# A change to a kernel

A Trainium2 kernel in raw Bass. Each change is traced through the code before it is run; then its result is given, and at the end why.

## The inputs

The reference program's inputs, by name, type and shape:

~~~text
x: float32 [8, 256, 256]
ctx_1024: float32 [8, 256, 256]
mask_SxS_bc0: bool [256, 256]
mask_BxSxS2_if1: int32 [8, 256, 256]
L0_xattn_Wq: float32 [256, 256]
L0_xattn_bq: float32 [256]
L0_xattn_Wk: float32 [256, 256]
L0_xattn_bk: float32 [256]
L0_xattn_Wv: float32 [256, 256]
L0_xattn_bv: float32 [256]
L0_xattn_gamma: float32 [256]
L0_xattn_beta: float32 [256]
L0_ffn_gate_w: float32 [8, 256]
L0_ffn_experts_gate_up: float32 [8, 704, 256]
L0_ffn_experts_down: float32 [8, 256, 352]
L0_ffn_shared_gate_w: float32 [704, 256]
L0_ffn_shared_up_w: float32 [704, 256]
L0_ffn_shared_down_w: float32 [256, 704]
L0_ffn_shared_expert_gate_w: float32 [1, 256]
L1_xattn_Wq: float32 [256, 256]
L1_xattn_Wk: float32 [256, 256]
L1_xattn_Wv: float32 [256, 256]
L1_xattn_hist_W: float32 [256, 512]
L1_xattn_hist_b: float32 [512]
L1_xattn_hist_ln_g: float32 [512]
L1_xattn_hist_ln_b: float32 [512]
L1_xattn_ctx_W1: float32 [512, 128]
L1_xattn_ctx_b1: float32 [128]
L1_xattn_ctx_W2: float32 [128, 1]
L1_xattn_ctx_b2: float32 [1]
L1_xattn_kg_W1: float32 [512, 256]
L1_xattn_kg_b1: float32 [256]
L1_xattn_kg_ln_g: float32 [256]
L1_xattn_kg_ln_b: float32 [256]
L1_xattn_kg_W2: float32 [256, 144]
L1_xattn_kg_b2: float32 [144]
L1_xattn_proj_W: float32 [256, 256]
L1_xattn_proj_b: float32 [256]
L1_ffn_Wg: float32 [256, 8]
L1_ffn_bg: float32 [8]
L1_ffn_W1: float32 [8, 256, 1024]
L1_ffn_b1: float32 [8, 1024]
L1_ffn_W2: float32 [8, 1024, 256]
L1_ffn_b2: float32 [8, 256]
L2_xattn_Wq: float32 [256, 256]
L2_xattn_bq: float32 [256]
L2_xattn_Wk: float32 [256, 256]
L2_xattn_bk: float32 [256]
L2_xattn_Wv: float32 [256, 256]
L2_xattn_bv: float32 [256]
L2_ffn_router_w0: float32 [256, 32]
L2_ffn_wg0: float32 [32, 256, 128]
L2_ffn_wu0: float32 [32, 256, 128]
L2_ffn_wd0: float32 [32, 128, 256]
L2_ffn_router_w1: float32 [256, 32]
L2_ffn_wg1: float32 [32, 256, 128]
L2_ffn_wu1: float32 [32, 256, 128]
L2_ffn_wd1: float32 [32, 128, 256]
L3_xattn_Wq: float32 [256, 256]
L3_xattn_bq: float32 [256]
L3_xattn_Wk: float32 [256, 256]
L3_xattn_bk: float32 [256]
L3_xattn_Wv: float32 [256, 256]
L3_xattn_bv: float32 [256]
L3_xattn_Wo: float32 [256, 256]
L3_xattn_bo: float32 [256]
L3_ffn_w_router: float32 [256, 32]
L3_ffn_w_gate: float32 [32, 256, 256]
L3_ffn_w_up: float32 [32, 256, 256]
L3_ffn_w_down: float32 [32, 256, 256]
~~~

## The kernel

This version passes the check below. Parts that the changes do not touch are left out, as marked.

~~~python
from contextlib import ExitStack
import concourse.bass as bass
from concourse import mybir
F32 = mybir.dt.float32
BF16 = mybir.dt.bfloat16
I32 = mybir.dt.int32
U32 = mybir.dt.uint32
U8 = mybir.dt.uint8
ALU = mybir.AluOpType
ACT = mybir.ActivationFunctionType
X = mybir.AxisListType.X
P = 128
B, SEQ, D = 8, 256, 256
TILES = B * SEQ // P
DC = D // P
QC = SEQ // P
HEADS, HD = 16, 16
# ... lines 18 to 22 left out
MOST_TILES = 64
YB = 4
class Steps:
    def __init__(self, engine, semaphore):
        self.engine, self.semaphore, self.n = engine, semaphore, 0
# ... lines 28 to 31 left out
class Core:
    def __init__(self, nc, whole):
        self.nc, self.whole = nc, whole
    def keep(self, name, shape, dtype=F32):
        return self.whole.enter_context(self.nc.sbuf_tensor(name, shape, dtype))
class Stage:
    def __init__(self, core, name):
        self.core, self.name, self.nc = core, name, core.nc
        self.stack = ExitStack()
        self.sems = []
# ... lines 42 to 48 left out
    def sb(self, name, shape, dtype=F32):
        return self.stack.enter_context(self.nc.sbuf_tensor(f"{self.name}_{name}", shape, dtype))
    def psum(self, name, shape, dtype=F32):
        return self.stack.enter_context(self.nc.psum_tensor(f"{self.name}_{name}", shape, dtype))
    def sem(self, name):
        self.sems.append(self.nc.alloc_semaphore(f"{self.name}_{name}"))
        return self.sems[-1]
    def block(self):
        return self.stack.enter_context(self.nc.Block())
def dyn(index, size=P):
    return bass.ds(index * size, size)
class RowNorm:
    def __init__(self, s, name, src, xn, xnT, ident, eps, group, ps_t, router=None, ps_l=None):
        self.src, self.xn, self.xnT, self.ident, self.eps = src, xn, xnT, ident, eps
        self.group, self.ps_t, self.router, self.ps_l = group, ps_t, router, ps_l
        self.st, self.mv = s.sb(f"{name}_st", [P, TILES, 6]), s.sb(f"{name}_mv", [P, TILES, 2])
        self.std, self.rstd, self.shift = (s.sb(f"{name}_{n}", [P, TILES]) for n in ("std", "rstd", "shift"))
        self.measured, self.aggregated, self.std_ready, self.inverted, self.scaled = (
            s.sem(f"{name}_{n}") for n in ("measured", "aggregated", "std_ready", "inverted", "scaled"))
        self.rows_ready, self.turned, self.columns_ready, self.routed = (
            s.sem(f"{name}_{n}") for n in ("rows_ready", "turned", "columns_ready", "routed"))
# ... lines 70 to 118 left out
        wq, wk, wv = (w[:, n * DC * D:(n + 1) * DC * D].rearrange("p (c n) -> p c n", c=DC) for n in range(3))
        bq, bk = w[:, W3:W3 + DC], w[:, W3 + DC:W3 + 2 * DC]
        bv, gb = s.sb("bv", [P, D]), s.sb("gb", [P, 2, D])
        E = router_dram.shape[1] // DC
        router = s.sb("router", [P, DC, E])
        ctx = s.sb("ctx", [P, 2, DC, SEQ])
# ... lines 125 to 127 left out
        negmax, total, inv = s.sb("negmax", [P, 2, QC]), s.sb("total", [P, 2, QC]), s.sb("inv", [P, 2, QC])
# ... lines 129 to 137 left out
        w_loaded, gb_loaded, router_loaded, biased = (s.sem(n) for n in ("w_loaded", "gb_loaded", "router_loaded", "biased"))
        ctx_loaded = [s.sem(f"ctx_loaded{p}") for p in range(2)]
        q_projected, k_projected, v_projected, q_ready, k_ready, v_ready = (
            s.sem(n) for n in ("q_projected", "k_projected", "v_projected", "q_ready", "k_ready", "v_ready"))
        scored, max_ready, probs_ready, inverted, turned, probsT_ready, mixed, added = (
            s.sem(n) for n in ("scored", "max_ready", "probs_ready", "inverted", "turned", "probsT_ready", "mixed",
                               "added"))
        centred, summed = s.sem("centred"), s.sem("summed")
        block = s.block()
# ... lines 147 to 175 left out
        def _(pool):
            pool.wait_ge(gb_loaded, 16)
            for t in range(TILES):
                pool.wait_ge(pre.rows_ready, t + 1)
                pool.tensor_tensor(x[:, t, :], x[:, t, :], gb[:, 1, :], ALU.add).then_inc(biased, 1)
# ... lines 181 to 202 left out
            def project_value(b):
                if b > 0:
                    pe.wait_ge(v_ready, b)
                for tc in range(QC):
                    for c in range(DC):
                        last = pe.matmul(ps_v[:, tc, :], ctx[:, b % 2, c, tc * P:(tc + 1) * P], wv[:, c, :],
                                         start=(c == 0), stop=(c == DC - 1))
                last.then_inc(v_projected, 1)
# ... lines 211 to 334 left out
            def place_value(b):
                v.wait_ge(v_projected, b + 1)
                if b >= 2:
                    v.wait_ge(mixed, b - 1)
                v.tensor_tensor(vv[:, b % 2, :, :], ps_v[:, :, :], bv[:, :].unsqueeze(1).to_broadcast([P, QC, D]),
                                ALU.add).then_inc(v_ready, 1)
# ... lines 341 to 402 left out
    def use(self, n):
        self.slot_of, self.coef = self.slots[n], self.coefs[n]
class FirstRows:
    COUNT = 3
    def __init__(self, s, ahead=8):
        self.ahead = ahead
        self.xg = s.sb("xg", [P, ahead, D])
        self.x_in = [s.sem(f"x_in{u}") for u in range(ahead)]
        self.past = [0] * ahead
# ... lines 412 to 421 left out
def route_stage(core, name, lg, E, K, NT, tb, ones, xn, xn_dram, first, bias=None, capacity=None, factor=1.0,
                prefetch=None, late=None):
# ... lines 424 to 446 left out
        own, maxed, shifted, exped = s.sem("own"), s.sem("maxed"), s.sem("shifted"), s.sem("exped")
# ... lines 448 to 452 left out
        block = s.block()
        @block.sync
        def _(sp):
            if bias is not None:
                sp.dma_start(bias_sb[:, :], bias.to_broadcast([P, E])).then_inc(bias_loaded, 16)
            if xn is not None:
                sp.dma_start(xn_dram.rearrange("(t p) d -> p t d", p=P), xn[:, :, :]).then_inc(xn_stored, 16)
            if prefetch is not None:
                prefetch(sp)
            if xn is not None:
                sp.wait_ge(xn_stored, 16)
# ... lines 464 to 475 left out
        def _(act):
            act.wait_ge(shifted, 2)
            act.activation(ex[:, :, :], ex[:, :, :], ACT.Exp).then_inc(exped, 1)
            act.activation(ek[:, :, :], ek[:, :, :], ACT.Exp).then_inc(exped, 1)
# ... lines 480 to 605 left out
        block = s.block()
        @block.sync
        def _(sp):
            sp.dma_start(router[:, :, :], router_dram.rearrange("p (c e) -> p c e", c=DC)).then_inc(router_loaded, 16)
            prefetch(sp)
        @block.vector
        def _(v):
            for g in range(TILES // GT):
                for t in range(GT * g, GT * (g + 1)):
                    norm.statistics(v, t)
                norm.aggregate(v, g)
                if g >= 1:
                    norm.scales(v, g - 1)
            norm.scales(v, TILES // GT - 1)
            norm.keep_logits(v, logits)
        @block.scalar
        def _(act):
            act.activation(warm[:, :], eps, ACT.Sqrt)
            for g in range(TILES // GT):
                norm.deviation(act, g)
                for t in range(GT * g, GT * (g + 1)):
                    norm.row(act, t)
                for k in (2 * g, 2 * g + 1):
                    norm.columns(act, k, k % 2)
# ... lines 630 to 640 left out
def experts_stage(core, name, NT, rows, chunks, w_dram, tb, xn_dram, y_dram, ident, ones, biased=False, ahead=8,
# ... lines 642 to 644 left out
    W = w_dram.shape[1]
# ... lines 646 to 663 left out
        block = s.block()
# ... lines 665 to 671 left out
        def _(pool):
            for j in range(first.COUNT, NT):
                if j >= ahead:
                    pool.wait_ge(turned, j - ahead + 1)
                first.gather(pool, tb, xn_dram, j)
# ... lines 677 to 798 left out
    def __init__(self, s, w_dram, ahead):
        self.w_dram, self.ahead = w_dram, ahead
        self.w = s.sb("w", [P, ahead, w_dram.shape[1]])
        self.loaded = [s.sem(f"loaded{u}") for u in range(ahead)]
# ... lines 803 to 805 left out
    def load_first(self, sp):
        for j in range(self.ahead):
            self.load(sp, j)
class Resident:
    def __init__(self, s, slots, W, together):
        self.together = together
        self.w = s.sb("w", [P, slots * W])
        self.W, self.loaded, self.transfers = W, s.sem("loaded"), 0
# ... lines 814 to 823 left out
    def __init__(self, x, rows, slot_of, coef, y_dram):
        self.x, self.rows, self.slot_of, self.coef, self.y_dram = x, rows, slot_of, coef, y_dram
# ... lines 826 to 830 left out
def resident_experts_stage(core, name, NT, E, chunks, weights, slot, tb, first, xn_dram, y_dram, ident, ones,
# ... lines 832 to 837 left out
    with Stage(core, name) as s:
# ... lines 839 to 849 left out
        block = s.block()
        @block.gpsimd
        def _(pool):
            for j in range(first.COUNT, NT):
                if j >= ahead:
                    pool.wait_ge(turned, j - ahead + 1)
                first.gather(pool, tb, xn_dram, j)
                if late is not None and j % 3 == 0 and late.EARLY <= j // 3 + late.EARLY - 2 < 2 * TILES:
                    late.gather(pool, j // 3 + late.EARLY - 2, j // 3 + late.EARLY - 1, late_in)
# ... lines 859 to 968 left out
        def _(sp):
            if prefetch is not None:
                prefetch(sp)
            for j in range(NT):
                sp.wait_ge(y_copied, j + 1)
# ... lines 974 to 980 stand in the diff
        warm = s.sb("warm", [P, 1])
        ps_n = s.psum("ps_n", [P, 2, 512])
        norm = RowNorm(s, "norm", x, xn, xnT, ident, eps, GT, ps_n)
# ... lines 984 to 989 stand in the diff
                if t >= DEEP:
                    pool.wait_ge(added, t - DEEP + 1)
                for k in range(K):
                    pool.indirect_dma_start(yg[:, t % DEEP, k, :], None, y_dram,
                                            bass.IndirectOffsetOnAxis(ap=tb.slot_of[:, t * K + k:t * K + k + 1], axis=0))\
                        .then_inc(y_in[t % DEEP][k], 16)
# ... lines 996 to 1013 left out
        def _(act):
            act.activation(warm[:, :], eps, ACT.Sqrt)
            for g in range(TILES // GT):
                norm.deviation(act, g)
                for t in range(GT * g, GT * (g + 1)):
                    norm.row(act, t)
                for k in (2 * g, 2 * g + 1):
                    norm.columns(act, k, k % 2)
        @block.tensor
        def _(pe):
            for k in range(TILES // 2):
                if k >= 2:
                    pe.wait_ge(norm.columns_ready, k - 1)
                norm.turn(pe, k, k % 2)
# ... lines 1028 to 1033 left out
        block = s.block()
        @block.gpsimd
        def _(pool):
            for t in range(TILES):
                pool.indirect_dma_start(yg[:, t, :], None, y_dram,
                                        bass.IndirectOffsetOnAxis(ap=tb.slot_of[:, t:t + 1], axis=0))\
                    .then_inc(y_in[t], 16)
# ... lines 1041 to 1051 left out
        def _(sp):
            rows = out.rearrange("(t p) d -> p t d", p=P)
            for g in range(TILES // GT):
                sp.wait_ge(added, GT * (g + 1))
                sp.dma_start(rows[:, GT * g:GT * (g + 1), :], x[:, GT * g:GT * (g + 1), :]).then_inc(stored, 16)
            sp.wait_ge(stored, 16 * (TILES // GT))
# ... lines 1058 to 1068 left out
        w_loaded, bias_loaded, router_loaded, biased = (
            s.sem(n) for n in ("w_loaded", "bias_loaded", "router_loaded", "biased"))
        turned, rowT_ready, multiplied, added = (s.sem(n) for n in ("turned", "rowT_ready", "multiplied", "added"))
        block = s.block()
        @block.sync
        def _(sp):
            sp.dma_start(bias[:, :], w_dram[0:1, DC * D:].to_broadcast([P, D])).then_inc(bias_loaded, 16)
            sp.dma_start(w[:, :], w_dram[:, 0:DC * D]).then_inc(w_loaded, 16)
            sp.dma_start(router[:, :, :], router_dram.rearrange("p (c e) -> p c e", c=DC)).then_inc(router_loaded, 16)
        @block.gpsimd
        def _(pool):
            pool.wait_ge(bias_loaded, 16)
            for k in range(PAIRS):
                pool.tensor_tensor(x[:, 2 * k:2 * k + 2, :], x[:, 2 * k:2 * k + 2, :],
                                   bias[:, :].unsqueeze(1).to_broadcast([P, 2, D]), ALU.add).then_inc(biased, 1)
# ... lines 1084 to 1152 left out
PLAIN, MASKED = range(2)
HALF = HEADS // 2
PIECES = 3
PRODUCTS = ((0, 0), (1, 0), (2, 0), (0, 1), (1, 1), (0, 2))
STACK = len(PRODUCTS) * HD
RUNS = tuple((HD * sum(range(n + 1, PIECES + 1)), n) for n in range(PIECES, 0, -1))
# ... lines 1159 to 1175 stand in the diff
        vv = s.sb("v", [P, SLOTS, QC, HALF, VW])
        probsT = s.sb("probsT", [P, HALF, QC * SEQ])
        negmax, max_rest = s.sb("negmax", [P, HALF * QC]), s.sb("max_rest", [P, HALF * QC])
        max_pieces = s.sb("max_pieces", [P, P], BF16)
        max_rows = s.sb("max_rows", [PIECES * HALF * QC, P], BF16)
# ... lines 1181 to 1183 left out
        max_piece = [max_pieces[:, n * HALF * QC:(n + 1) * HALF * QC] for n in range(PIECES)]
        ps_m, ps_e = s.psum("ps_m", [P, 2, 512]), s.psum("ps_e", [P, 2, 512])
# ... lines 1186 to 1195 stand in the diff
            s.sem(n) for n in ("pieces_ready", "scored", "maxed", "max_split", "max_turned", "rows_ready"))
        stacked, max_placed = ([s.sem(f"{n}{r}") for r in range(SLOTS)] for n in ("stacked", "max_placed"))
# ... lines 1198 to 1206 stand in the diff
            engine.wait_ge(qk_taken, u + 1)
            if u > 1:
                engine.wait_ge(written, 16 * piece_dmas * (u - 1))
            got = pieces[:, u % 2]
            engine.tensor_copy(flat(got[:, 0, :, :]), flat(qk[:, :, :])).then_inc(split_steps, 1)
            engine.wait_ge(split_steps, 3 * u + 1)
            engine.tensor_tensor(flat(rest[:, :, :]), flat(qk[:, :, :]), flat(got[:, 0, :, :]), ALU.subtract)\
                .then_inc(split_steps, 1)
            engine.wait_ge(split_steps, 3 * u + 2)
            engine.sem_inc(qk_free, 1)
            engine.tensor_copy(flat(got[:, 1, :, :]), flat(rest[:, :, :])).then_inc(split_steps, 1)
            engine.wait_ge(split_steps, 3 * u + 3)
            engine.tensor_tensor(flat(got[:, 2, :, :]), flat(rest[:, :, :]), flat(got[:, 1, :, :]),
                                 ALU.subtract).then_inc(pieces_ready, 1)
# ... lines 1221 to 1234 stand in the diff
                sp.wait_ge(pieces_ready, u + 1)
                for side in range(2):
                    sp.dma_start(piece_rows[u % 2, side].rearrange("a d j n -> (d j) a n"),
                                 pieces[:, u % 2, :, side, :]).then_inc(written, 16)
            def stack(u):
                r = u % SLOTS
                sp.wait_ge(written, 16 * piece_dmas * (u + 1))
                if u >= SLOTS:
                    sp.wait_ge(scoredT, HALF * (u - SLOTS + 1))
                for row, count in RUNS:
# ... lines 1245 to 1247 left out
                    same = piece_rows[u % 2, 1, PIECES - count].rearrange("d j n -> d (j n)").unsqueeze(0)
                    sp.dma_start(stackK[row:row + count * HD, r, :, :].rearrange("r j n -> r (j n)"),
# ... lines 1250 to 1287 stand in the diff
            pool.memset(vv[:, :, :, :, HD:HD + 1], 1.0)
            pool.memset(max_pieces[:, PIECES * HALF * QC:], 0.0).then_inc(constants, 1)
            for u in range(SPLIT_BY_DVE, ROUNDS):
                split(pool, u)
        @block.tensor
        def _(pe):
            pe.wait_ge(w_loaded, 16)
            def project_query_key(u):
                b, p = divmod(u, 2)
                pe.wait_ge(ctx_loaded[b % 2], 16 * (b // 2 + 1))
# ... lines 1298 to 1306 left out
            def project_value(u, turned):
                b, p = divmod(u, 2)
                pe.wait_ge(ctx_loaded[b % 2], 16 * (b // 2 + 1))
                if u > 0:
                    pe.wait_ge(v_placed, u)
                if turned:
                    pe.wait_ge(rows_ready, turned)
                for tc in range(QC):
                    for c in range(DC):
                        last = pe.matmul(ps_v[:, tc * P:(tc + 1) * P], ctx[:, b % 2, c, tc * P:(tc + 1) * P],
# ... lines 1317 to 1337 stand in the diff
                pe.wait_ge(v_placed, min(max(u + 2, 3), ROUNDS))
                pe.transpose(ps_r, max_pieces[:, :], ident16[:, :]).then_inc(max_turned, 1)
            def scoreT(u, h):
# ... lines 1341 to 1347 stand in the diff
                    pe.wait_ge(exped, n - 1)
                rows = STACK + PIECES
                if masking:
                    pe.matmul(out, ident16[:, :], mask_add[:, 1, b % 2, :], start=True, stop=False,
                              skip_group_check=True)
# ... lines 1353 to 1369 left out
            def turn_back(u):
# ... lines 1371 to 1374 left out
                    last = pe.transpose(ps_b[:, n * P:(n + 1) * P], mixedT[:, n * P:(n + 1) * P], ident[:, :])
# ... lines 1376 to 1384 stand in the diff
                if u == 0:
# ... lines 1386 to 1403 left out
            mix(ROUNDS - 1, 1)
            turn_back(ROUNDS - 1)
# ... lines 1406 to 1411 stand in the diff
            def copy_mixed(u):
                act.wait_ge(mixed, 2 * u + 2)
# ... lines 1414 to 1420 stand in the diff
                    if u > 0:
                        act.wait_ge(mixed, 2 * (u - 1) + h // GH + 1)
                    act.activation(probsT[:, h, :], ps_e[:, h % 2, :], ACT.Exp).then_inc(exped, 1)
                    if h == 1 and u > 0:
# ... lines 1425 to 1435 stand in the diff
                p = u % 2
                v.wait_ge(projected, u + 1)
                if u > 0:
                    v.wait_ge(qk_free, u)
# ... lines 1440 to 1443 left out
            def place_value(u):
# ... lines 1445 to 1451 stand in the diff
                    last = v.tensor_tensor(vv[:, r, tc, :, 0:HD],
                                           ps_v[:, tc * P:(tc + 1) * P].rearrange("p (j d) -> p j d", d=HD),
                                           bv[:, p * P:(p + 1) * P].rearrange("p (j d) -> p j d", d=HD), ALU.add)
                last.then_inc(v_placed, 1)
# ... lines 1456 to 1462 stand in the diff
                                ALU.max, negate=True).then_inc(maxed, 1)
            def split_max(u):
                v.wait_ge(maxed, HALF * (u + 1))
# ... lines 1466 to 1491 left out
            if masking:
                v.wait_ge(mask_loaded, 16)
                make_mask(0, 0, mask_ready)
                make_mask(1, 0, maskT_ready)
            for u in range(4):
# ... lines 1497 to 1504 stand in the diff
            if masking:
                v.wait_ge(mask_loaded, 32)
# ... lines 1507 to 1509 left out
            for u in range(ROUNDS):
# ... lines 1511 to 1516 left out
                for h in range(HALF):
# ... lines 1518 to 1521 left out
                    if masking and h == 2 and u % 2 == 1 and (u + 3) // 2 < B:
                        v.wait_ge(mask_loaded, 16 * ((u + 3) // 2 + 1))
                        make_mask(0, (u + 3) // 2, mask_ready)
# ... lines 1525 to 1545 stand in the diff
        sT = s.sb("sT", [P, 2, QC, SEQ + 2])
# ... lines 1547 to 1551 left out
        mixed_sb = s.sb("mixed_sb", [P, QC, HALF, HD])
# ... lines 1553 to 1564 stand in the diff
            s.sem(n) for n in ("maxed", "exped", "turned", "probsT_ready", "mixed", "mixedT_ready", "turned_back", "taken", "own"))
        rows_passed = s.sem("rows_passed")
        stacked = [s.sem(f"stacked{r}") for r in range(SLOTS)]
        block = s.block()
        def heads(i, r, lags):
            for h in range(HALF):
# ... lines 1571 to 1573 left out
                        step(i + H // ALL, H % ALL)
# ... lines 1575 to 1583 stand in the diff
                u = SLOTS * i + r
# ... lines 1585 to 1588 left out
                for side in range(2):
                    sp.dma_start(piece_rows[r % 2, side].rearrange("a d j n -> (d j) a n"),
                                 pieces[:, :, side, :]).then_inc(written, 16)
            def stack(i, r):
                u = SLOTS * i + r
                sp.wait_ge(written, 16 * piece_dmas * (u + 1))
                passed()
                if not (isinstance(i, int) and u < SLOTS):
                    sp.wait_ge(scored, HALF * (u - SLOTS + 1))
                for row, count in RUNS:
                    sp.dma_start(stackQ[row:row + count * HD, r, :, :].rearrange("r j n -> r (j n)"),
                                 piece_rows[r % 2, 0, 0:count].rearrange("a d j n -> (a d) (j n)"))\
                        .then_inc(stacked[r], 16)
# ... lines 1602 to 1621 stand in the diff
                sequence(i, 0, True)
# ... lines 1623 to 1627 left out
        def _(pe):
            for credit in (turned, mixed, convolved):
                pe.sem_inc(credit, 2)
            pe.wait_ge(w_loaded, 16)
            def project_query_key(i, r):
# ... lines 1633 to 1637 left out
                for n, weights in enumerate((wq, wk)):
                    for c in range(DC):
                        last = pe.matmul(ps_p[:, n * SEQ:(n + 1) * SEQ], weights[:, c, p * P:(p + 1) * P],
                                         xnT[:, c, dyn(b, SEQ)], start=(c == 0), stop=(c == DC - 1))
# ... lines 1642 to 1653 stand in the diff
                r, h, n = H // HALF, H % HALF, ALL * i + H
                if h == 0:
                    pe.wait_ge(stacked[r], 16 * stack_dmas * (i + 1))
                pe.wait_ge(masked, n + 1)
# ... lines 1658 to 1660 left out
                last.then_inc(scored, 1)
            def convolve(i, H):
                h, n = H % HALF, ALL * i + H
                out = ps_c[:, h % 2, :]
                if not (isinstance(i, int) and n < 2):
                    pe.wait_ge(maxed, n - 1)
# ... lines 1667 to 1932 left out
        ctx = s.sb("ctx", [P, 2, DC, SEQ])
# ... lines 1934 to 1949 left out
        w_loaded, share_ready, gu_ready, silu_ready, h_ready, y_ready, added = (
            s.sem(n) for n in ("w_loaded", "share_ready", "gu_ready", "silu_ready", "h_ready", "y_ready", "added"))
# ... lines 1952 to 1959 left out
        block = s.block()
# ... lines 1961 to 2104 left out
        def _(pool):
            pool.memset(w_cols[:, :, :], 0.0)
            pool.memset(pick[:, :, :], 1.0).then_inc(pool_own, 1)
            pool.wait_ge(pool_own, 1)
            pool.affine_select(out=pick[:, :, :], in_=pick[:, :, :], compare_op=ALU.is_equal, fill=0.0, base=0,
                               pattern=[[-1, B], [0, P]], channel_multiplier=1).then_inc(pool_own, 1)
# ... lines 2111 to 2288 left out
def build(nc, ins, outs, stages=99):
    i = ins
    with ExitStack() as whole:
        core = Core(nc, whole)
        x = core.keep("x", [P, TILES, D])
        xn = core.keep("xn", [P, TILES, D])
        xnT = core.keep("xnT", [P, DC, TILES * P])
        ident = core.keep("ident", [P, P])
        eps = core.keep("eps", [P, 1])
        ones = core.keep("ones", [P, P])
        ident16 = core.keep("ident16", [P, P], BF16)
        logits = core.keep("logits", [P, TILES, 64])
        tb = Tables(core, MOST_TILES)
        xn_dram = nc.dram_tensor("xn_rows", (TILES * P, D), F32).ap()
        y_dram = nc.dram_tensor("y_rows", (MOST_TILES * P, D), F32).ap()
        y_second = nc.dram_tensor("y_rows_b", (MOST_TILES * P, D), F32).ap()
        piece_rows = nc.dram_tensor("piece_rows", (2, 2, PIECES, HD, HALF, SEQ), BF16).ap()
# ... lines 2306 to 2335 left out
        NT = TILES * 2 + 7
        with Stage(core, "weights0") as weights:
            resident, first = Resident(weights, 8, 2 * 2 * 352 + 3 * D, 1), FirstRows(weights)
            route_stage(core, "route0", logits[:, :, 0:8], 8, 2, NT, tb, ones, xn, xn_dram, first,
                        prefetch=lambda sp: resident.load(sp, i["experts0"], 0, 8, 0))
            resident_experts_stage(core, "experts0", NT, 8, [P, P, 96], resident, 0, tb, first, xn_dram, y_dram,
                                   ident, ones)
        with Stage(core, "layer1") as layer1:
# ... lines 2344 to 2352 stand in the diff
            first = FirstRows(rows, ahead=4)
            route_stage(core, "route1", logits[:, :, 0:8], 8, 1, NT, tb, ones, xn, xn_dram, first,
# ... lines 2355 to 2363 stand in the diff
            norm_route_stage(core, "norm2f", x, xn, xnT, i["router2"], logits, ident, eps[:, 0:1],
                             lambda sp: resident.load(sp, i["experts2_0"], 0, 32, 8))
            route_stage(core, "route2_0", logits[:, :, 0:32], 32, 2, NT, tb, ones, xn, xn_dram, first, factor=0.5)
            resident_experts_stage(core, "experts2_0", NT, 32, [P], resident, 8, tb, first, xn_dram, y_dram,
                                   ident, ones, prefetch=lambda sp: resident.load(sp, i["experts2_1"], 0, 8, 0))
# ... lines 2369 to 2372 left out
            route_stage(core, "route2_1", logits[:, :, 32:64], 32, 2, NT, tb, ones, None, xn_dram, first, factor=0.5,
# ... lines 2374 to 2382 stand in the diff
            in_order, first = InOrder(weights, i["experts3"], 8), FirstRows(weights)
            route_stage(core, "route3", logits[:, :, 0:32], 32, 1, 32, tb, ones, xn, xn_dram, first, capacity=CAP,
                        prefetch=in_order.load_first)
# ... lines 2386 to 2388 left out
def _columns(w):
    K, n = w.shape
# ... lines 2391 to 2407 left out
        E, _, F = gate.shape
# ... lines 2409 to 2416 left out
    I = g("L0_ffn_experts_down").shape[2]
# ... lines 2418 to 2470 left out
~~~

## The check

Each version is built for the chip and then run in the instruction-level simulator with its race detector on. The run must end, and the outputs must be finite and agree with the reference within bounds. A version can fail by a data race, a semaphore race, a deadlock, NaN or inf, wrong values, a read of memory that it has not written, or a refusal by the build. The simulator fills memory that was never written with NaN and refuses most reads of bytes that still belong to an earlier tile. The race detector takes semaphore waits and drains, with what follows from them, as order. Queue order serves between TensorE's matmuls and transposes, except in the row-tile case below; on another engine it does not order a compute instruction's write after an earlier compute instruction's read, whatever the distance. It also counts as data races, when nothing orders them, two engines on one PSUM bank and 32-partition quadrant, reads included; two matmuls from different row tiles of one tiling mode into one bank and quadrant; and two Pool instructions in which different Q7 cores both read or both write the same 16 partitions, the cores being counted from each operand's start partition. A wait on an engine's compute instruction covers its earlier compute instructions. Most reads of SBUF or PSUM bytes last written under another tensor's name are refused, padding included.

## Change 1, to the kernel above

~~~diff
--- before.py
+++ after.py
@@ -974,7 +974,7 @@
                 sp.dma_start(y_dram[j * P:(j + 1) * P, :], y[:, j % YB, :]).then_inc(stored[j % YB], 16)
             for p in range(YB):
                 sp.wait_ge(stored[p], 16 * ((NT + YB - 1 - p) // YB))
-def combine_norm_stage(core, name, K, tb, y_dram, x, xn, xnT, ident, eps):
+def combine_norm_stage(core, name, K, tb, y_dram, x, xn, xnT, ident, eps, prefetch):
     GT, DEEP = 4, 8
     with Stage(core, name) as s:
         yg = s.sb("yg", [P, DEEP, K, D])
@@ -984,6 +984,9 @@
         y_in = [[s.sem(f"y_in{p}{k}") for k in range(K)] for p in range(DEEP)]
         first_added, added = s.sem("first_added"), s.sem("added")
         block = s.block()
+        @block.sync
+        def _(sp):
+            prefetch(sp)
         @block.gpsimd
         def _(pool):
             for t in range(TILES):
@@ -1159,17 +1162,39 @@
 SLOTS = 4
 LOOPS = 2 * B // SLOTS
 VW = LANE
-def split_heads_stage(core, name, mode, xnT, ctxT, w_dram, dst, ident, ident16, ones, piece_rows,
-                      mask=None):
+class HeadInputs:
+    def __init__(self, s, w_dram, ctxT=None, mask=None, mask_type=I32):
+        self.w_dram, self.ctxT, self.mask = w_dram, ctxT, mask
+        WB = 3 * DC * D
+        self.w, self.bv = s.sb("w", [P, WB + 2 * DC + D]), s.sb("bv", [P, D])
+        self.ctx = s.sb("ctx", [P, 2, DC, SEQ])
+        self.mask_in = None if mask is None else s.sb("mask_in", [P, 2, QC * SEQ], mask_type)
+        self.w_loaded, self.bv_loaded, self.mask_loaded = (s.sem(n) for n in ("w_loaded", "bv_loaded", "mask_loaded"))
+        self.ctx_loaded = [s.sem(f"ctx_loaded{p}") for p in range(2)]
+    def load_mask(self, sp, b):
+        sp.dma_start(self.mask_in[:, :, :].rearrange("p a n -> p (a n)"), self.mask[b * P:(b + 1) * P, :])\
+            .then_inc(self.mask_loaded, 16)
+    def load_context(self, sp, b):
+        sp.dma_start(self.ctx[:, b % 2, :, :].rearrange("p c n -> p (c n)"), self.ctxT[b * P:(b + 1) * P, :])\
+            .then_inc(self.ctx_loaded[b % 2], 16)
+    def load_first(self, sp):
+        sp.dma_start(self.w[:, :], self.w_dram).then_inc(self.w_loaded, 16)
+        if self.ctxT is not None:
+            sp.dma_start(self.bv[:, :], self.w_dram[0:1, 3 * DC * D + 2 * DC:].to_broadcast([P, D]))\
+                .then_inc(self.bv_loaded, 16)
+            for b in range(2):
+                self.load_context(sp, b)
+        if self.mask is not None:
+            self.load_mask(sp, 0)
+def split_heads_stage(core, name, mode, xnT, inputs, dst, ident, ident16, ones, piece_rows):
     WB = 3 * DC * D
     ROUNDS = 2 * B
     masking = mode == MASKED
     piece_dmas, stack_dmas = 2, 2 * len(RUNS)
     with Stage(core, name) as s:
-        w = s.sb("w", [P, WB + 2 * DC + D])
+        w, bv, ctx, ctx_loaded = inputs.w, inputs.bv, inputs.ctx, inputs.ctx_loaded
+        w_loaded, bv_loaded = inputs.w_loaded, inputs.bv_loaded
         wq, wk, wv = (w[:, n * DC * D:(n + 1) * DC * D].rearrange("p (c n) -> p c n", c=DC) for n in range(3))
-        bv = s.sb("bv", [P, D])
-        ctx = s.sb("ctx", [P, 2, DC, SEQ])
         qk, rest = s.sb("qk", [P, 2, SEQ]), s.sb("rest", [P, 2, SEQ])
         pieces = s.sb("pieces", [P, 2, PIECES, 2, SEQ], BF16)
         stackQ, stackK = (s.sb(n, [P, SLOTS, HALF, SEQ], BF16) for n in ("stackQ", "stackK"))
@@ -1186,10 +1211,8 @@
         ps_qk, ps_o, ps_b = (s.psum(n, [P, 512]) for n in ("ps_qk", "ps_o", "ps_b"))
         ps_vr = s.psum("ps_vr", [P, 512])
         ps_v, ps_r = ps_vr[:, 0:QC * P], ps_vr[:, QC * P:QC * P + P // 2].bitcast(BF16)
-        split_steps, qk_free = s.sem("split_steps"), s.sem("qk_free")
-        w_loaded, bv_loaded, constants, written = (
-            s.sem(n) for n in ("w_loaded", "bv_loaded", "constants", "written"))
-        ctx_loaded = [s.sem(f"ctx_loaded{p}") for p in range(2)]
+        split_steps, qk_free, rows_set = (s.sem(n) for n in ("split_steps", "qk_free", "rows_set"))
+        constants, written = s.sem("constants"), s.sem("written")
         projected, v_projected, qk_taken, v_placed = (s.sem(n) for n in
                                                       ("projected", "v_projected", "qk_taken", "v_placed"))
         pieces_ready, scored, maxed, max_split, max_turned, rows_ready = (
@@ -1198,9 +1221,10 @@
         scoredT, exped, mixed, mixedT_ready, turned_back, taken, own = (
             s.sem(n) for n in ("scoredT", "exped", "mixed", "mixedT_ready", "turned_back", "taken", "own"))
         if masking:
-            mask_in = s.sb("mask_in", [P, 2, QC * SEQ], I32)
+            mask_in, mask_loaded = inputs.mask_in, inputs.mask_loaded
             mask_add = s.sb("mask_add", [P, 2, 2, QC * SEQ], BF16)
-            mask_loaded, mask_ready, maskT_ready = s.sem("mask_loaded"), s.sem("mask_ready"), s.sem("maskT_ready")
+            masked = s.sb("masked", [P, 2, QC, SEQ])
+            mask_ready, maskT_ready = s.sem("mask_ready"), s.sem("maskT_ready")
         block = s.block()
         flat = lambda t: t.rearrange("p a n -> p (a n)")
         def split(engine, u):
@@ -1221,14 +1245,6 @@
         SPLIT_BY_DVE = 2
         @block.sync
         def _(sp):
-            sp.dma_start(w[:, :], w_dram).then_inc(w_loaded, 16)
-            for b in range(2):
-                sp.dma_start(ctx[:, b, :, :].rearrange("p c n -> p (c n)"), ctxT[b * P:(b + 1) * P, :])\
-                    .then_inc(ctx_loaded[b], 16)
-            sp.dma_start(bv[:, :], w_dram[0:1, WB + 2 * DC:].to_broadcast([P, D])).then_inc(bv_loaded, 16)
-            def load_mask(b):
-                sp.dma_start(mask_in[:, :, :].rearrange("p a n -> p (a n)"), mask[b * P:(b + 1) * P, :])\
-                    .then_inc(mask_loaded, 16)
             def put_pieces(u):
                 if u >= 2:
                     sp.wait_ge(stacked[(u - 2) % SLOTS], 16 * stack_dmas * ((u - 2) // SLOTS + 1))
@@ -1250,38 +1266,25 @@
                                  same.to_broadcast([count, HD, HALF * SEQ])).then_inc(stacked[r], 16)
             def context(b):
                 sp.wait_ge(v_projected, 2 * (b - 2) + 2)
-                sp.dma_start(ctx[:, b % 2, :, :].rearrange("p c n -> p (c n)"), ctxT[b * P:(b + 1) * P, :])\
-                    .then_inc(ctx_loaded[b % 2], 16)
-            def place_max(u):
-                r = u % SLOTS
-                sp.wait_ge(rows_ready, u + 1)
-                for n in range(PIECES):
-                    sp.dma_start(stackQ[STACK + n:STACK + n + 1, r, :, :].rearrange("a j (q n) -> a (j q) n", q=QC),
-                                 max_rows[n * HALF * QC:(n + 1) * HALF * QC, :])\
-                        .then_inc(max_placed[r], 16)
-            if masking:
-                load_mask(0)
+                inputs.load_context(sp, b)
             for u in range(3):
                 put_pieces(u)
                 stack(u)
             if masking:
                 sp.wait_ge(maskT_ready, 1)
-                load_mask(1)
+                inputs.load_mask(sp, 1)
             put_pieces(3)
             context(2)
-            place_max(0)
             for u in range(ROUNDS):
                 if u % 2 and (u + 5) // 2 < B:
                     context((u + 5) // 2)
                 if u + 3 < ROUNDS:
                     stack(u + 3)
-                if u + 1 < ROUNDS:
-                    place_max(u + 1)
                 if u + 4 < ROUNDS:
                     put_pieces(u + 4)
                 if masking and u % 2 == 0 and u // 2 + 2 < B:
                     sp.wait_ge(maskT_ready, u // 2 + 2)
-                    load_mask(u // 2 + 2)
+                    inputs.load_mask(sp, u // 2 + 2)
         @block.gpsimd
         def _(pool):
             pool.memset(vv[:, :, :, :, HD + 1:VW], 0.0)
@@ -1317,21 +1320,15 @@
                                          wv[:, c, p * P:(p + 1) * P], start=(c == 0), stop=(c == DC - 1))
                 last.then_inc(v_projected, 1)
             def score(u, h):
-                n, r, b = HALF * u + h, u % SLOTS, u // 2
+                n, r = HALF * u + h, u % SLOTS
                 out = ps_m[:, h % 2, :]
                 if h == 0:
                     pe.wait_ge(stacked[r], 16 * stack_dmas * (u // SLOTS + 1))
-                    if masking:
-                        pe.wait_ge(mask_ready, b + 1)
                 if n >= 2:
                     pe.wait_ge(maxed, n - 1)
-                if masking:
-                    pe.matmul(out, ident16[:, :], mask_add[:, 0, b % 2, :], start=True, stop=False,
-                              skip_group_check=True)
                 for qc in range(QC):
                     last = pe.matmul(out[:, qc * SEQ:(qc + 1) * SEQ], stackQ[0:STACK, r, h, qc * P:(qc + 1) * P],
-                                     stackK[0:STACK, r, h, :], start=not masking,
-                                     stop=(qc == QC - 1 or not masking), skip_group_check=True)
+                                     stackK[0:STACK, r, h, :], start=True, stop=True)
                 last.then_inc(scored, 1)
             def turn_max(u):
                 pe.wait_ge(max_split, u + 1)
@@ -1341,7 +1338,8 @@
                 n, r, b = HALF * u + h, u % SLOTS, u // 2
                 out = ps_e[:, h % 2, :]
                 if h == 0:
-                    pe.wait_ge(max_placed[r], 16 * PIECES * (u // SLOTS + 1))
+                    pe.wait_ge(rows_set, min(u // 2, 1) + 1)
+                    pe.wait_ge(max_placed[r], 16 * (u // SLOTS + 1))
                     if masking:
                         pe.wait_ge(maskT_ready, b + 1)
                 if n >= 2:
@@ -1376,9 +1374,9 @@
                 last.then_inc(turned_back, 1)
             for u in range(4):
                 project_query_key(u)
-                if u < 3:
-                    project_value(u, 0)
-            pe.wait_ge(constants, 2)
+                if u > 0:
+                    project_value(u - 1, 0)
+            pe.wait_ge(constants, 1)
             for u in range(2):
                 for h in range(HALF):
                     score(u, h)
@@ -1406,6 +1404,10 @@
         @block.scalar
         def _(act):
             act.activation(warm[:, :], ones[:, 0:1], ACT.Exp)
+            def constant_rows(r0, r1):
+                act.activation(stackK[STACK:STACK + PIECES, r0:r1, :, :].rearrange("a r j n -> a (r j n)"),
+                               ones[STACK:STACK + PIECES, 0:1].to_broadcast([PIECES, (r1 - r0) * HALF * SEQ]),
+                               ACT.Copy, scale=-1.0 if masking else 1.0).then_inc(rows_set, 1)
             def copy_max(u):
                 act.wait_ge(max_turned, u + 1)
                 act.copy(max_rows[:, :], ps_r[0:PIECES * HALF * QC, :]).then_inc(rows_ready, 1)
@@ -1414,7 +1416,15 @@
                 if u > 0:
                     act.wait_ge(turned_back, u)
                 act.copy(mixedT[:, :], ps_o[:, :]).then_inc(mixedT_ready, 1)
+            def place_max(u):
+                r = u % SLOTS
+                act.wait_ge(rows_ready, u + 1)
+                act.dma_start(stackQ[STACK:STACK + PIECES, r, :, :].rearrange("a j (q n) -> a (j q) n", q=QC),
+                              max_rows[:, :]).then_inc(max_placed[r], 16)
+            constant_rows(0, SLOTS // 2)
+            constant_rows(SLOTS // 2, SLOTS)
             copy_max(0)
+            place_max(0)
             for u in range(ROUNDS):
                 for h in range(HALF):
                     act.wait_ge(scoredT, HALF * u + h + 1)
@@ -1425,11 +1435,12 @@
                         copy_mixed(u - 1)
                     if h == 2 and u + 1 < ROUNDS:
                         copy_max(u + 1)
+                    if h == 3 and u + 1 < ROUNDS:
+                        place_max(u + 1)
             copy_mixed(ROUNDS - 1)
         @block.vector
         def _(v):
             steps = Steps(v, own)
-            v.memset(stackK[STACK:STACK + PIECES, :, :, :], 1.0).then_inc(constants, 1)
             v.wait_ge(w_loaded, 16)
             v.wait_ge(bv_loaded, 16)
             def take_query_key(u):
@@ -1445,7 +1456,7 @@
                 r, p = u % SLOTS, u % 2
                 v.wait_ge(v_projected, u + 1)
                 if u == 0:
-                    v.wait_ge(constants, 2)
+                    v.wait_ge(constants, 1)
                 if u >= SLOTS:
                     v.wait_ge(mixed, 2 * (u - SLOTS) + 2)
                 for tc in range(QC):
@@ -1456,7 +1467,24 @@
             def make_mask(which, b, ready):
                 v.tensor_scalar(mask_add[:, which, b % 2, :], mask_in[:, which, :], 0.0, NEG_BIG,
                                 ALU.is_equal, ALU.mult).then_inc(ready, 1)
+            def masked_max(u, h):
+                n, b = HALF * u + h, u // 2
+                v.wait_ge(scored, n + 1)
+                if h == 0:
+                    v.wait_ge(mask_ready, b + 1)
+                if n >= 2:
+                    v.wait_ge(maxed, n - 1)
+                for qc in range(QC):
+                    m = QC * h + qc
+                    last = v.tensor_tensor_reduce(out=masked[:, h % 2, qc, :],
+                                                  in0=ps_m[:, h % 2, qc * SEQ:(qc + 1) * SEQ],
+                                                  in1=mask_add[:, 0, b % 2, qc * SEQ:(qc + 1) * SEQ], scale=1.0,
+                                                  scalar=-3.0e38, op0=ALU.add, op1=ALU.max,
+                                                  accum_out=negmax[:, m:m + 1])
+                last.then_inc(maxed, 1)
             def row_max(u, h):
+                if masking:
+                    return masked_max(u, h)
                 v.wait_ge(scored, HALF * u + h + 1)
                 v.tensor_reduce(negmax[:, QC * h:QC * (h + 1)],
                                 ps_m[:, h % 2, :].rearrange("p (k n) -> p k n", k=QC), X,
@@ -1497,8 +1525,8 @@
                 take_query_key(u)
                 if u < SPLIT_BY_DVE:
                     split(v, u)
-                if u < 3:
-                    place_value(u)
+                if u > 0:
+                    place_value(u - 1)
             for h in range(HALF):
                 row_max(0, h)
             split_max(0)
@@ -1525,21 +1553,20 @@
                     if h == 5 and u > 0:
                         finish(u - 1)
             finish(ROUNDS - 1)
-def conv_heads_stage(core, name, xnT, w_dram, dst, ident, ident16, ones, mask, kernels, piece_rows):
+def conv_heads_stage(core, name, xnT, inputs, dst, ident, ident16, ones, kernels, piece_rows):
     WB = 3 * DC * D
     ALL = SLOTS * HALF
     piece_dmas, stack_dmas = 2, 2 * len(RUNS)
     def at(i, r):
         return i + r // SLOTS, r % SLOTS
     with Stage(core, name) as s:
-        w = s.sb("w", [P, WB + 2 * DC + D])
+        w, w_loaded, ctx, ctx_loaded = inputs.w, inputs.w_loaded, inputs.ctx, inputs.ctx_loaded
+        mask_in, masks_loaded = inputs.mask_in, inputs.mask_loaded
         wq, wk, wv = (w[:, n * DC * D:(n + 1) * DC * D].rearrange("p (c n) -> p c n", c=DC) for n in range(3))
-        ctx = s.sb("ctx", [P, DC, SEQ])
         qk, rest = s.sb("qk", [P, 2, SEQ]), s.sb("rest", [P, 2, SEQ])
         pieces = s.sb("pieces", [P, PIECES, 2, SEQ], BF16)
         stackQ, stackK = (s.sb(n, [STACK, SLOTS, HALF, SEQ], BF16) for n in ("stackQ", "stackK"))
         vv = s.sb("v", [P, SLOTS, QC, HALF, VW])
-        mask_in = s.sb("mask_in", [P, 2, QC * SEQ], U8)
         keepT, mask_add = s.sb("keepT", [P, QC, SEQ]), s.sb("mask_add", [P, QC, SEQ])
         shifts, band = s.sb("shifts", [P, TAPS, P + 2]), s.sb("band", [P, 2, TAPS, P + 2])
         taps = s.sb("taps", [P, 2, HALF, TAPS * TAPS])
@@ -1553,12 +1580,10 @@
         warm = s.sb("warm", [P, 1])
         ps_s, ps_c, ps_t = (s.psum(n, [P, 2, 512]) for n in ("ps_s", "ps_c", "ps_t"))
         ps_p, ps_o = s.psum("ps_p", [P, 512]), s.psum("ps_o", [P, 512])
-        sp_passed, split_steps, w_loaded, ctx_loaded, written = (
-            s.sem(n) for n in ("sp_passed", "split_steps", "w_loaded", "ctx_loaded", "written"))
+        sp_passed, split_steps, written = (s.sem(n) for n in ("sp_passed", "split_steps", "written"))
         projected, v_projected, qk_taken, v_placed, pieces_ready = (
             s.sem(n) for n in ("projected", "v_projected", "qk_taken", "v_placed", "pieces_ready"))
-        masks_loaded, masks_ready, shifts_ready, taps_ready = (
-            s.sem(n) for n in ("masks_loaded", "masks_ready", "shifts_ready", "taps_ready"))
+        masks_ready, shifts_ready, taps_ready = (s.sem(n) for n in ("masks_ready", "shifts_ready", "taps_ready"))
         scored, masked, band_free, band_begun, band_ready, convolved = (
             s.sem(n) for n in ("scored", "masked", "band_free", "band_begun", "band_ready", "convolved"))
         maxed, exped, turned, probsT_ready, mixed, mixedT_ready, turned_back, taken, own = (
@@ -1575,9 +1600,8 @@
                 yield h
         @block.sync
         def _(sp):
-            sp.dma_start(w[:, :], w_dram).then_inc(w_loaded, 16)
-            sp.dma_start(ctx[:, :, :], xnT[:, :, 0:SEQ]).then_inc(ctx_loaded, 16)
-            sp.dma_start(mask_in[:, :, :], mask.rearrange("p (a n) -> p a n", a=2)).then_inc(masks_loaded, 16)
+            for b in range(2):
+                sp.dma_start(ctx[:, b, :, :], xnT[:, :, b * SEQ:(b + 1) * SEQ]).then_inc(ctx_loaded[b], 16)
             def passed():
                 sp.sem_inc(sp_passed, 1)
             def put_pieces(i, r):
@@ -1602,20 +1626,21 @@
                     same = piece_rows[r % 2, 1, PIECES - count].rearrange("d j n -> d (j n)").unsqueeze(0)
                     sp.dma_start(stackK[row:row + count * HD, r, :, :].rearrange("r j n -> r (j n)"),
                                  same.to_broadcast([count, HD, HALF * SEQ])).then_inc(stacked[r], 16)
-            def context(b):
-                sp.wait_ge(v_projected, 2 * b)
+            def context(i, r):
+                b = 2 * i + r // 2 + 1
+                sp.wait_ge(v_projected, 2 * (b - 1))
                 passed()
-                sp.dma_start(ctx[:, :, :], xnT[:, :, dyn(b, SEQ)]).then_inc(ctx_loaded, 16)
+                sp.dma_start(ctx[:, (r // 2 + 1) % 2, :, :], xnT[:, :, dyn(b, SEQ)])\
+                    .then_inc(ctx_loaded[(r // 2 + 1) % 2], 16)
             def sequence(i, r, more):
                 stack(*at(i, r - 1))
                 put_pieces(i, r)
                 stack(i, r)
                 if more:
-                    context(2 * i + r // 2 + 1)
+                    context(i, r)
                 put_pieces(i, r + 1)
             put_pieces(0, 0)
             stack(0, 0)
-            context(1)
             put_pieces(0, 1)
             sequence(0, 2, True)
             with sp.Fori(1, LOOPS - 1) as i:
@@ -1642,12 +1667,12 @@
                 last.then_inc(projected, 1)
             def project_value(i, r):
                 b, p = 2 * i + r // 2, r % 2
-                pe.wait_ge(ctx_loaded, 16 * (b + 1))
+                pe.wait_ge(ctx_loaded[(r // 2) % 2], 16 * (i + 1))
                 pe.wait_ge(qk_taken, SLOTS * i + r + 1)
                 for tc in range(QC):
                     out = ps_p[:, tc * P:(tc + 1) * P]
                     for c in range(DC):
-                        last = pe.matmul(out, ctx[:, c, tc * P:(tc + 1) * P], wv[:, c, p * P:(p + 1) * P],
+                        last = pe.matmul(out, ctx[:, (r // 2) % 2, c, tc * P:(tc + 1) * P], wv[:, c, p * P:(p + 1) * P],
                                          start=(c == 0), stop=(c == DC - 1))
                 last.then_inc(v_projected, 1)
             def score(i, H):
@@ -2344,9 +2369,10 @@
             kernels = layer1.sb("kernels", [P, B * HEADS * TAPS * TAPS])
             shared_kernels_stage(core, "shared0", xnT, logits[:, :, 8], i["shared0"], x, i["ctxT"], i, ident, ones,
                                  eps[:, 0:1], tb, kernels)
-            combine_norm_stage(core, "combine0", 2, tb, y_dram[0:NT * P, :], x, xn, xnT, ident, eps[:, 0:1])
-            conv_heads_stage(core, "heads1", xnT, i["heads1"], xn, ident, ident16, ones, i["mask1"],
-                             kernels, piece_rows)
+            inputs = HeadInputs(layer1, i["heads1"], mask=i["mask1"], mask_type=U8)
+            combine_norm_stage(core, "combine0", 2, tb, y_dram[0:NT * P, :], x, xn, xnT, ident, eps[:, 0:1],
+                               inputs.load_first)
+            conv_heads_stage(core, "heads1", xnT, inputs, xn, ident, ident16, ones, kernels, piece_rows)
         project_norm_stage(core, "proj1", x, xn, xn, xnT, i["proj1"], i["router1"], logits, ident, eps[:, 0:1])
         NT = TILES + 7
         with Stage(core, "rows1") as rows:
@@ -2355,9 +2381,11 @@
                         bias=i["router_bias1"])
             experts_stage(core, "experts1", NT, P, [P] * 8, i["experts1"], tb, xn_dram, y_dram, ident, ones,
                           biased=True, ahead=4, first=first)
-        combine_norm_stage(core, "combine1", 1, tb, y_dram[0:NT * P, :], x, xn, xnT, ident, eps[:, 0:1])
-        split_heads_stage(core, "heads2", MASKED, xnT, i["ctxT"], i["heads2"], x, ident, ident16, ones,
-                          piece_rows, mask=i["mask2"])
+        with Stage(core, "layer2") as layer2:
+            inputs = HeadInputs(layer2, i["heads2"], i["ctxT"], i["mask2"])
+            combine_norm_stage(core, "combine1", 1, tb, y_dram[0:NT * P, :], x, xn, xnT, ident, eps[:, 0:1],
+                               inputs.load_first)
+            split_heads_stage(core, "heads2", MASKED, xnT, inputs, x, ident, ident16, ones, piece_rows)
         NT = TILES * 2 + 31
         with Stage(core, "weights2") as weights:
             resident, first = Resident(weights, 40, 3 * D, 4), FirstRows(weights)
@@ -2374,9 +2402,12 @@
                         prefetch=lambda sp: resident.load(sp, i["experts2_1"], 8, 32, 8), late=late)
             resident_experts_stage(core, "experts2_1", NT, 32, [P], resident, 0, tb, first, xn_dram, y_second,
                                    ident, ones, late=late)
-        combine_norm_stage(core, "combine2_1", 2, tb, y_second[0:NT * P, :], x, xn, xnT, ident, eps[:, 0:1])
-        tb.use(0)
-        split_heads_stage(core, "heads3", PLAIN, xnT, i["ctxT"], i["heads3"], xn, ident, ident16, ones, piece_rows)
+        with Stage(core, "layer3") as layer3:
+            inputs = HeadInputs(layer3, i["heads3"], i["ctxT"])
+            combine_norm_stage(core, "combine2_1", 2, tb, y_second[0:NT * P, :], x, xn, xnT, ident, eps[:, 0:1],
+                               inputs.load_first)
+            tb.use(0)
+            split_heads_stage(core, "heads3", PLAIN, xnT, inputs, xn, ident, ident16, ones, piece_rows)
         project_norm_stage(core, "proj3", x, xn, xn, xnT, i["proj3"], i["router3"], logits, ident, eps[:, 0:1])
         CAP = -(-5 * TILES * P // (4 * 32))
         with Stage(core, "weights3") as weights:
~~~

### Trace

**1. Hunks in order.**
- `combine_norm_stage`: new `prefetch`, and a sync block that calls it.
- `HeadInputs`: owns `w`, `bv`, `ctx`, `mask_in` and their load semaphores.
- `split_heads_stage`: uses those, adds `rows_set` and `masked` [P,2,QC,SEQ]. The SP preamble loads go, `place_max` moves to ACT as one DMA, and `score` loses its mask matmul. `scoreT` waits change, `constants` is 1, values shift one round, the constant rows move to ACT, and `masked_max` is new.
- `conv_heads_stage`: inputs passed in; `ctx` has two halves with a semaphore each.
- `build`: `layer1`, `layer2`, `layer3` hold the inputs across combine and heads.

**2. Prefetch lifetime.** Does a buffer or semaphore die between the load and its use? `HeadInputs(layer2, ...)` allocates in the outer stage, and the combine stage opens and closes inside it. The loads increment `w_loaded`, `ctx_loaded[p]` and so on, and the heads stage waits on the same objects. In layer1 `ctxT` is None, so `load_first` sends `w` and mask rows 0..127, which the old `mask.rearrange("p (a n) -> p a n", a=2)` covered. The conv stage had no `bv`, and none is loaded.

**3. Space.** Split heads grows by `masked`, 2·2·256·4 = 4096 B. Its large printed buffers include stackQ and stackK at 16 KiB each, probsT 16, w about 7, pieces 6, ctx 4, mask_in 4, mask_add 4, plus x, xn, xnT at 16 each: far under 208 KiB. Conv grows by 2 KiB of ctx and 1 KiB of bv; its total cannot be formed, as `kernels` depends on unprinted TAPS.

**4. Constant rows.** ACT writes `stackK[96:99, r0:r1]` from `ones[96:99, 0:1]`, broadcast to 2·8·256 = 4096 elements; both operands start at partition 96 in SBUF. Who waits? `rows_set` reaches 1 for slots 0,1 and 2 for slots 2,3. `scoreT` waits `min(u // 2, 1) + 1`: u=0,1 → 1; u=2 onward → 2. Score reads only rows 0:96, so it needs no wait. SP's stack DMAs write rows 0..95, disjoint bytes. The removed DVE memset leaves Pool's single `constants` increment, matched by both printed waits of 1.

**5. Sign.** Is the maximum still subtracted? Plain mode keeps `negate=True` with rows of 1.0. Masked mode stores +max with rows of −1.0 (`scale=-1.0 if masking`). The product is −max in both. Only the transposed score subtracts it, so the sign agrees.

**6. `place_max` on ACT.** The destination is 3 × 16 × 128 and the source 48 × 128. Source row n·16+m maps to partition 96+n, block m, the same map as the three old DMAs. One DMA gives 16, and the wait is `16 * (u // SLOTS + 1)`: u=0 → 16, u=4 → 32, u=15 → 64. Are the unequal ranks legal? The old form paired [1,16,128] with [16,128], also of unequal rank, but only by a size-1 dimension. Element counts match at 6144; whether the builder demands more is not printed, a residual H risk.

**7. `max_rows` reuse.** Could `copy_max(u+1)` at h==2 overwrite rows the DMA still reads? By then ACT has waited `scoredT` ≥ 8u+3, and `scoreT(u,0)` ran only after `max_placed[r]` at its full count. The DMA has landed. `place_max(u+1)` at h==3 waits `rows_ready` ≥ u+2, from its own earlier copy. It overwrites the slot last read by `scoreT(u-3)`, whose `scoredT` ACT has passed. The wait cannot stall, as the increment is already queued on ACT.

**8. `score` without the mask.** Each qc is one complete matmul, `start=True, stop=True`, in columns 0:256 and 256:512 of one bank. As the Trainium skill's PSUM page says, a start clears bits rather than data over the bank, so qc=0's values survive. Reuse waits `maxed` ≥ n−1: for n=2, one increment, made by the last qc of n=0, so both DVE reads of that bank are finished.

**9. `masked_max`.** It takes one PSUM input and one SBUF input, with an SBUF output, within the VectorE limit of one PSUM tensor. The column is m = 2h+qc, matching the old slice `QC*h:QC*(h+1)`. `masked[:, h % 2]` is rewritten two heads later, behind `maxed` ≥ n−1. `split_max` waits `maxed` ≥ 8(u+1). `last` carries the increment and covers the earlier qc. Overwriting negmax in the next round follows `split_max`'s reads; lines 1466 on, holding its inner waits, are left out and unchanged.

**10. `mask_add[:, 0]` hazards.** Its reader is now DVE. The read after write is closed by `mask_ready` ≥ b+1: u=0 needs 1, u=2 needs 2, u=4 needs 3. Can refilling overtake a read? At u=1, h==2, `make_mask(0, 2)` rewrites half 0, read last by `masked_max(1,7)`, n=15. `split_max(1)` waits `maxed` ≥ 16, and `masked_max(2,1)` (n=17) also waits 16. Its exact place in the loop is not printed; PE's old `mask_ready` wait before scoring already forced each mask to be made before the row maxima that need it, so DVE's self-wait adds no cycle.

**11. Value shift.** PE order is qk0, qk1, v0, qk2, v1, qk3, v2; DVE order is take0, take1, place0, take2, place1, take3, place2. `project_value(1)` waits `v_placed` ≥ 1 and place0 precedes take2 on DVE, so each wait is met earlier on the other side. Still three values, and `turn_max(0)` waits 3. SP's `context(2)` waits `v_projected` ≥ 2, reached at v1.

**12. Conv `ctx`.** The prologue loads b=0,1, giving 16 on each semaphore. `sequence(0,2)` loads b=2 into half (1+1)%2 = 0 after `v_projected` ≥ 2, both readers of b=0. Loop i=1: r=0 loads b=3 into half 1 after 4; r=2 loads b=4 into half 0 after 6. PE waits 16·(i+1) on half r//2: b=2 is i=1, r=0, 32 on half 0; b=3, 32 on half 1; b=7 is i=3, r=2, 64 on half 1, being loads 1, 3, 5, 7. Counts agree, and each overwrite follows both reads.

**13. `sp_passed`.** Removing `context(1)` drops one increment from the prologue. No printed line waits on it; lines that might are left out.

**14. Weighing.** No printed line yields a race, stall or bad value. The riskiest new access is ACT's DMA from `max_rows` beside the next `copy_max`, closed by `max_placed` in `scoreT` followed by ACT's `scoredT` wait. Residual doubt lies in the builder's view of the 3×16×128 DMA and of `tensor_tensor_reduce`, and in unseen `sp_passed` waits. The forecast is a pass.

Verdict before the run: it passes the check (chance of passing: 72 in 100).

### Result

The version passed the check.

## Why change 1 passed

A near version failed with a data race:

~~~text
RaceCondition: Serialization hazard (Pool instruction with Q7 core 6 writing SBUF partitions 96-111 then Pool instruction with Q7 core 0 writing SBUF partitions 96-111): the earlier instruction is Pool instruction #568 and engine Pool is only synchronized with Pool instructions through #565 when the current instruction issues; two Q7 cores both reading, or both writing, the same 16 SBUF partitions at the same time can corrupt data and hang the Pool engine (seen on trn2 hardware). Make the Pool engine wait for the earlier instruction's completion before it issues the current one.
Earlier instruction:
[cut]
~~~

From that version to this one:

~~~diff
--- before.py
+++ after.py
@@ -1212,5 +1212,5 @@
         ps_vr = s.psum("ps_vr", [P, 512])
         ps_v, ps_r = ps_vr[:, 0:QC * P], ps_vr[:, QC * P:QC * P + P // 2].bitcast(BF16)
-        split_steps, qk_free = s.sem("split_steps"), s.sem("qk_free")
+        split_steps, qk_free, rows_set = (s.sem(n) for n in ("split_steps", "qk_free", "rows_set"))
         constants, written = s.sem("constants"), s.sem("written")
         projected, v_projected, qk_taken, v_placed = (s.sem(n) for n in
@@ -1291,5 +1291,4 @@
             pool.memset(vv[:, :, :, :, HD:HD + 1], 1.0)
             pool.memset(max_pieces[:, PIECES * HALF * QC:], 0.0).then_inc(constants, 1)
-            pool.memset(stackK[STACK:STACK + PIECES, :, :, :], -1.0 if masking else 1.0).then_inc(constants, 1)
             for u in range(SPLIT_BY_DVE, ROUNDS):
                 split(pool, u)
@@ -1340,4 +1339,5 @@
                 out = ps_e[:, h % 2, :]
                 if h == 0:
+                    pe.wait_ge(rows_set, min(u // 2, 1) + 1)
                     pe.wait_ge(max_placed[r], 16 * (u // SLOTS + 1))
                     if masking:
@@ -1377,5 +1377,5 @@
                 if u > 0:
                     project_value(u - 1, 0)
-            pe.wait_ge(constants, 2)
+            pe.wait_ge(constants, 1)
             for u in range(2):
                 for h in range(HALF):
@@ -1405,4 +1405,8 @@
         def _(act):
             act.activation(warm[:, :], ones[:, 0:1], ACT.Exp)
+            def constant_rows(r0, r1):
+                act.activation(stackK[STACK:STACK + PIECES, r0:r1, :, :].rearrange("a r j n -> a (r j n)"),
+                               ones[STACK:STACK + PIECES, 0:1].to_broadcast([PIECES, (r1 - r0) * HALF * SEQ]),
+                               ACT.Copy, scale=-1.0 if masking else 1.0).then_inc(rows_set, 1)
             def copy_max(u):
                 act.wait_ge(max_turned, u + 1)
@@ -1418,4 +1422,6 @@
                 act.dma_start(stackQ[STACK:STACK + PIECES, r, :, :].rearrange("a j (q n) -> a (j q) n", q=QC),
                               max_rows[:, :]).then_inc(max_placed[r], 16)
+            constant_rows(0, SLOTS // 2)
+            constant_rows(SLOTS // 2, SLOTS)
             copy_max(0)
             place_max(0)
~~~

The easiest place to break was the choice of engine for the constant rows `stackK[STACK:STACK + PIECES, ...]`, which start at partition 96. In the near version Pool wrote them with `pool.memset(stackK[STACK:STACK + PIECES, :, :, :], ...)`, straight after memsets of `vv` and `max_pieces` that start at partition 0.

Cores are counted from the operand's start partition (the check's rule). In the earlier memsets core 6 writes partitions 96-111. In the `stackK` memset core 0 writes rows inside that block. The Trainium skill's GPSIMD page says consecutive Pool instructions are no barrier between cores. No wait stood between, and the message reports Pool synchronized only through #565. The earlier instruction, #568, is likely the `max_pieces` memset and the later one the `stackK` memset; the operands are not printed.

In this version ACT writes the rows through `constant_rows`, so no Pool instruction starting at 96 follows. The three remaining Pool memsets all start at partition 0, so each core keeps its own partitions. In the earlier passing kernel `v.memset(stackK...)` on VectorE gave the same protection. The consumer is ordered by `pe.wait_ge(rows_set, min(u // 2, 1) + 1)`: 1 for slots 0 and 1, 2 from round 2. `constants` drops to one increment, matching both waits of 1.

The trace in hindsight. The forecast was right. Step 4 decided it: it placed the rows on ACT, matched the `rows_set` counts of 1 and 2 to the slots, and matched `constants` to its waits. Step 4 did not ask which Q7 core writes which partitions, the hazard that ACT avoids, and step 14 named the `max_rows` DMA as riskiest instead. Steps 10 and 13 leaned on left-out lines: the place of `make_mask` in the loop and any `sp_passed` waits. The result settles, for the build and simulator, the open doubts about the 3×16×128 DMA, `tensor_tensor_reduce` and the `sp_passed` count. Behaviour on a chip is not run.

To carry over. When a small write that starts at a high partition moves to another engine, check whether it lands on Pool next to full-height Pool writes: count the Q7 cores from each operand's start partition and look for a completion wait between them.
